# A change to a kernel

A Trainium2 kernel in raw Bass. Each change is traced through the code before it is run; then its result is given, and at the end why.

## The inputs

From the reference program:

~~~python
kernel_name = 'mk_lm_tower_d1_tok_ids1024_r4_afb59c'
~~~

The reference program's inputs, by name, type and shape:

~~~text
x: int32 [8, 512]
L0_tok_embeddings: float32 [8000, 256]
L0_attn_Wk: float32 [256, 256]
L0_attn_bk: float32 [256]
L0_attn_Wq: float32 [256, 256]
L0_attn_bq: float32 [256]
L0_attn_Wv: float32 [256, 256]
L0_attn_bv: float32 [256]
L0_attn_Wbeta: float32 [16, 256]
L0_attn_bbeta: float32 [16]
L0_attn_conv_k: float32 [256, 4]
L0_attn_conv_q: float32 [256, 4]
L0_attn_conv_v: float32 [256, 4]
L0_attn_rms_w: float32 [16]
L0_attn_Wout: float32 [256, 256]
L0_attn_bout: float32 [256]
L0_ffn_router_DE: float32 [256, 8]
L0_ffn_w_in_shared_FD: float32 [512, 256]
L0_ffn_w_out_shared_DF: float32 [256, 512]
L0_ffn_w_swiglu_FD: float32 [512, 256]
L0_ffn_w_in_eDF: float32 [8, 256, 512]
L0_ffn_w_swiglu_eDF: float32 [8, 256, 512]
L0_ffn_w_out_eFD: float32 [8, 512, 256]
~~~

## The kernel

This version passes the check below. Parts that the changes do not touch are left out, as marked.

~~~python
from contextlib import ExitStack
import numpy as np
import concourse.bass as bass
from concourse import mybir
P = 128
B, L, D = 8, 512, 256
H, DH = 16, 16
C = 32
TILES = L // P
NT = B * TILES
CH = P // C
KH = D // P
VOCAB = 8000
E, F = 8, 512
FK = F // P
# ... lines 16 to 21 stand in the diff
U32 = mybir.dt.uint32
ALU = mybir.AluOpType
ACT = mybir.ActivationFunctionType
AX = mybir.AxisListType.X
class Chain:
    def __init__(self, eng, sem, base=0):
        self.eng, self.sem, self.base, self.n = eng, sem, base, 0
    def did(self, ins):
        ins.then_inc(self.sem, 1)
        self.n += 1
        return self.n
    def wait(self, n=None):
        self.eng.wait_ge(self.sem, self.base + (self.n if n is None else n) + 1)
def wait_apart(dve, tick, sem, value):
    dve.wait_ge(sem, value + 1)
    dve.memset(tick, 0.0)
def consts():
    tri = lambda n: n * (n + 1) / 2.0
    p = np.arange(P)
    where, parts, at = {}, [], 0
    def add(name, a):
        nonlocal at
        a = np.asarray(a, np.float64).reshape(P, -1)
        where[name] = (at, a.shape[1])
        parts.append(a)
        at += a.shape[1]
# ... lines 48 to 65 left out
            for t in range(TILES):
                back[:, t, u, m, :] = p[:, None] == (32 * t + H * u + (m * P + p[None, :]) // DH)
    add("to_heads", fwd)
# ... lines 69 to 74 stand in the diff
          where):
    n_dram = nc.dram_tensor("chunk_gram_dram", [B, HP, L, ROW], F32, kind="Internal").ap()
    x_dram = nc.dram_tensor("chunk_inverse_dram", [B, HP, L, ROW], F32, kind="Internal").ap()
    kT_dram = nc.dram_tensor("k_channels_dram", [B, P, KH * L], F32, kind="Internal").ap()
# ... lines 79 to 84 stand in the diff
        def sb(ctx, name, shape, dt=F32):
            return ctx.enter_context(nc.sbuf_tensor(name, shape, dt))
        def ps(ctx, name, shape):
            return ctx.enter_context(nc.psum_tensor(name, shape, F32))
        def sem(ctx, name):
            made.append(ctx.enter_context(nc.semaphore(name)))
            return made[-1]
        def start_at_one():
            with nc.Block() as block:
                @block.sync
                def _(sp):
                    for s in made:
# ... lines 97 to 103 stand in the diff
            return cst[:, a:a + n]
        ident = table("ident")
        headblock = table("headblock")
        with ExitStack() as ctx:
            ids_sb = sb(ctx, "ids_sb", [P, NT], I32)
# ... lines 109 to 118 left out
            xT = sb(ctx, "xT", [P, KH, L])
# ... lines 120 to 130 left out
            neta = sb(ctx, "neta", [P, TILES, H])
            k_tok = sb(ctx, "k_tok", [P, TILES, D])
            v_tok = sb(ctx, "v_tok", [P, TILES, D])
# ... lines 134 to 139 stand in the diff
            p_p = [ps(ctx, f"p_p{i}", [P, L]) for i in range(2)]
            p_g = [ps(ctx, f"p_g{i}", [P, TILES, 2, ROW]) for i in range(4)]
            p_n = [p_g[i][:].rearrange("p t g x -> p (t g x)") for i in range(2)]
# ... lines 143 to 148 stand in the diff
            s_xT = sem(ctx, "xT_ready")
            s_bps = sem(ctx, "beta_summed")
            s_lin = sem(ctx, "beta_biased")
# ... lines 152 to 158 left out
            s_std = sem(ctx, "std_ready")
# ... lines 160 to 178 left out
            CHAIN_A = 6 * (TAPS - 1) + 1 + 2 + 1 + 2 * (C - 1) - 1
            start_at_one()
            with nc.Block() as block:
                @block.sync
                def _(sp):
                    sp.dma_start(ids_sb[:], ids).then_inc(s_ids, 16)
# ... lines 185 to 190 stand in the diff
                        sp.dma_start(qT_dram[b], qT[:].rearrange("p k l -> p (k l)")).then_inc(s_st, 16)
                        sp.wait_ge(s_kt, b * 2 + 3)
                        sp.dma_start(k_dram[b], k_tok[:].rearrange("p t d -> p (t d)")).then_inc(s_st, 16)
                        sp.wait_ge(s_bv, b * 4 + 5)
                        sp.dma_start(bv_dram[b], bv[:].rearrange("p t h u d -> p (t h u d)")).then_inc(s_st, 16)
                        sp.wait_ge(s_inv, b + 1)
                        sp.wait_ge(s_ng, b * 8 + 9)
                        for t in range(TILES):
                            sp.dma_start(n_dram[b, :, t * P:(t + 1) * P, :].rearrange("g p x -> p g x"),
                                         ng[:, t]).then_inc(s_ngst, 16)
                        sp.wait_ge(s_ngst, b * 64 + 65)
                        sp.dma_start(nx[:].rearrange("p i g j -> p (i g j)"),
                                     n_dram[b].rearrange("g (c i) x -> (g c) (i x)", i=C)).then_inc(s_nx, 16)
# ... lines 204 to 213 stand in the diff
                    for t in range(NT):
                        pool.indirect_dma_start(h[:, t, :], None, emb, bass.IndirectOffsetOnAxis(ids_sb[:, t:t + 1].bitcast(U32), 0),
                                                bounds_check=VOCAB - 1, oob_is_err=False).then_inc(s_emb, 16)
                    pool.wait_ge(s_emb, 16 * NT)
                @block.tensor
                def _(pe):
                    pe.wait_ge(s_w, 16 * 6 + 1)
                    with pe.Fori(0, B) as b:
# ... lines 222 to 259 left out
                        for u in range(4):
# ... lines 261 to 266 left out
                            for s in range(4):
                                t, k = 2 * (u % 2) + s // 2, s % 2
                                src = kT[:, k, t * P:(t + 1) * P] if u < 2 else cv[:, 2, k, t * P:(t + 1) * P]
# ... lines 270 to 280 left out
                def _(act):
# ... lines 282 to 284 left out
                    with act.Fori(0, B) as b:
# ... lines 286 to 303 left out
                        for k in range(KH):
                            for e in range(2):
                                a, _n = where["parity"]
                                act.activation(kM[:, k, e, :], kT[:, k, :], ACT.Copy,
                                               scale=cst[:, a + e:a + e + 1]).then_inc(s_km, 1)
# ... lines 309 to 318 left out
                def _(dve):
# ... lines 320 to 333 left out
                    with dve.Fori(0, B) as b:
                        link = Chain(dve, s_chain, b * CHAIN_A)
# ... lines 336 to 343 left out
                        for n in range(6):
# ... lines 345 to 348 left out
                            for j in range(TAPS):
# ... lines 350 to 353 left out
                                else:
                                    link.wait()
                                    ins = dve.scalar_tensor_tensor(cv[:, p, m, :], x, w, cv[:, p, m, :], ALU.mult, ALU.add)
# ... lines 357 to 369 left out
                        for n in range(4):
                            dst = (kT, qT)[n // KH]
# ... lines 372 to 375 left out
                        for u in range(4):
                            t = slice(2 * (u % 2), 2 * (u % 2) + 2)
                            dve.wait_ge(s_kt if u < 2 else s_vt, b * 2 + u % 2 + 2)
                            src = (k_tok if u < 2 else v_tok)[:, t, :].rearrange("p t (h d) -> p t h d", d=DH)
# ... lines 380 to 405 left out
        with ExitStack() as ctx:
# ... lines 407 to 436 left out
            xn = sb(ctx, "xn", [P, D])
            xnT = sb(ctx, "xnT", [P, KH, P])
            score = sb(ctx, "score", [P, E])
# ... lines 440 to 446 stand in the diff
            p_r = ps(ctx, "p_r", [P, L])
            p_acc = ps(ctx, "p_acc", [P, 2, KH, P])
            p_st = [ps(ctx, f"p_st{i}", [P, KH, 2, P]) for i in range(2)]
            p_o = ps(ctx, "p_o", [P, 2, KH, P])
            p_out = ps(ctx, "p_out", [P, L])
            names = ("b_weights", "batch_loaded", "xbd_zeroed", "xbd_loaded0", "xbd_loaded1", "q_masked", "yz_summed", "yz_out",
                     "y_transposed", "yT_ready", "weights_summed", "weights_masked", "state_cleared", "old_reads",
# ... lines 454 to 463 stand in the diff
                def _(sp):
                    for dst, src in ((wout_sb[:], wout), (router_sb[:], router), (bout_sb[:], bout), (rms_sb[:], rms)):
                        sp.dma_start(dst, src).then_inc(S["b_weights"], 16)
                    sp.wait_ge(S["xbd_zeroed"], 2 + 1)
                    with sp.Fori(0, B) as b:
                        sp.wait_ge(S["o_summed"], b * TILES + 1)
                        sp.wait_ge(S["d_summed"], b * TILES + 1)
                        sp.wait_ge(S["q_masked"], b * 4 + 1)
                        for dst, src in ((kT[:].rearrange("p k l -> p (k l)"), kT_dram[b]),
                                         (qT[:].rearrange("p k l -> p (k l)"), qT_dram[b]),
                                         (k_tok[:].rearrange("p t d -> p (t d)"), k_dram[b]),
                                         (bv[:].rearrange("p t h d -> p (t h d)"), bv_dram[b])):
                            sp.dma_start(dst, src).then_inc(S["batch_loaded"], 16)
                        for t in range(TILES):
                            sp.wait_ge(S["yz_summed"], b * TILES + max(t - 1, 0) + 1)
                            for c in range(CH):
                                for g in range(HP):
                                    sp.dma_start(xbd[t % 2][c * C:(c + 1) * C, g, :, c * C:(c + 1) * C],
                                                 x_dram[b, g, t * P + c * C:t * P + (c + 1) * C, :].rearrange(
                                                     "p (e i) -> p e i", e=2)).then_inc(S[f"xbd_loaded{t % 2}"], 16)
                @block.gpsimd
                def _(pool):
                    for i in range(2):
                        pool.memset(xbd[i][:], 0.0).then_inc(S["xbd_zeroed"], 1)
                    pool.wait_ge(S["b_weights"], 64 + 1)
                    with pool.Fori(0, B) as b:
                        def residual(t):
                            pool.wait_ge(S["xn_ready"], b * TILES + t + 1)
                            pool.tensor_tensor(hb[:], h[:, b * TILES + t, :], bout_sb[:], ALU.add).then_inc(S["hb_ready"], 1)
                        for t in range(TILES):
                            if t:
                                residual(t - 1)
                            pool.wait_ge(S["u_ready"], b * NC_BATCH + (t + 1) * CH + 1)
                            pool.wait_ge(S["d_summed"], b * TILES + t + 1)
                            a, _n = where["tri_before"]
                            pool.tensor_tensor(uw[:], u[:], cst[:, a + t:a + t + 1].to_broadcast([P, D]),
                                               ALU.mult).then_inc(S["uw_ready"], 1)
                        residual(TILES - 1)
                @block.tensor
                def _(pe):
                    pe.wait_ge(S["b_weights"], 64 + 1)
                    with pe.Fori(0, B) as b:
                        def tile0(t):
                            return b * TILES + t
# ... lines 508 to 564 left out
                        def new_reads(t):
                            pe.wait_ge(S["od_ready"], tile0(t) + 2)
                            pe.wait_ge(S["weights_masked"], tile0(t) * 4 + 5)
                            for hd in range(H):
                                ins = pe.matmul(p_o[:, 0, hd // 8, (hd % 8) * DH:(hd % 8 + 1) * DH], st[t % 2][:, hd, :],
                                                u[:, hd * DH:(hd + 1) * DH], start=False, stop=(hd == H - 1),
                                                skip_group_check=True)
# ... lines 572 to 581 left out
                            pe.wait_ge(S["score_copied"], tile0(t) + 1)
# ... lines 583 to 590 left out
                        def route(t):
                            pe.wait_ge(S["xnT_ready"], tile0(t) + 2)
                            for k in range(KH):
                                ins = pe.matmul(p_out[:, D:D + E], xnT[:, k, :], router_sb[:, k, :], start=(k == 0), stop=(k == KH - 1))
                            ins.then_inc(S["scored"], 1)
# ... lines 596 to 637 left out
                def _(act):
                    act.wait_ge(S["b_weights"], 64 + 1)
                    with act.Fori(0, B) as b:
                        def tile0(t):
                            return b * TILES + t
# ... lines 643 to 653 left out
                        def od_out(t):
# ... lines 655 to 657 left out
                            act.activation(od[:], p_o[:, 1, :, :].rearrange("p k l -> p (k l)"), ACT.Copy,
                                           scale=cst[:, a + t:a + t + 1]).then_inc(S["od_ready"], 1)
# ... lines 660 to 663 left out
                            act.wait_ge(S["oms_ready"], tile0(t) + 2)
                            act.activation(orms[:], oms[:], ACT.Sqrt).then_inc(S["orms_ready"], 1)
                        def row_sqrt(t):
                            act.wait_ge(S["var_ready"], tile0(t) + 2)
                            act.activation(std[:], rstd[:], ACT.Sqrt).then_inc(S["std_ready"], 1)
                        def oT_out(t):
                            act.wait_ge(S["o_transposed"], tile0(t) + 2)
                            act.activation(oT[:].rearrange("p k l -> p (k l)"), p_tr[:, 0:D], ACT.Copy,
                                           scale=rms_sb[:, 0:1]).then_inc(S["oT_ready"], 1)
# ... lines 673 to 680 left out
                        for k in range(KH):
                            for e in range(2):
                                a, _n = where["parity"]
                                act.activation(qM[:, k, e, :], qT[:, k, :], ACT.Copy,
                                               scale=cst[:, a + e:a + e + 1]).then_inc(S["q_masked"], 1)
# ... lines 686 to 698 left out
                        head_sqrt(TILES - 1)
                        oT_out(TILES - 1)
# ... lines 701 to 708 stand in the diff
                    with dve.Fori(0, B) as b:
                        link = Chain(dve, S["vector_chain_b"], b * CHAIN_B)
                        def tile0(t):
                            return b * TILES + t
                        def update(t, c):
# ... lines 714 to 720 left out
                            dve.tensor_tensor(u[r, :], z_tok[t % 2][r, :], p_r[r, 0:D], ALU.subtract).then_inc(S["u_ready"], 1)
                            dve.wait_ge(S["w_summed"], n + 2)
                            dve.tensor_tensor(w_bd[:], p_acc[:, 0], headblock.unsqueeze(1).to_broadcast([P, KH, P]),
                                              ALU.mult).then_inc(S["w_ready"], 1)
# ... lines 725 to 743 left out
                            dve.tensor_scalar(oms[:], oms[:], 1.0 / DH, 1e-6, ALU.mult, ALU.add).then_inc(S["oms_ready"], 1)
                            dve.wait_ge(S["orms_ready"], tile0(t) + 2)
# ... lines 746 to 749 left out
                        def residual_norm(t):
# ... lines 751 to 755 left out
                            wait_apart(dve, tick[:], link.sem, link.base + link.n)
                            link.did(dve.bn_stats(stats[:], hh))
                            wait_apart(dve, tick[:], link.sem, link.base + link.n)
                            link.did(dve.bn_aggr(mv[:], stats[:]))
                            link.wait()
                            dve.tensor_scalar(rstd[:], mv[:, 1:2], 1e-5, None, ALU.add).then_inc(S["var_ready"], 1)
                            dve.wait_ge(S["std_ready"], tile0(t) + 2)
                            link.did(dve.reciprocal(rstd[:], std[:]))
                            link.wait()
                            dve.tensor_scalar(xn[:], hh, mv[:, 0:1], rstd[:, 0:1], ALU.subtract, ALU.mult).then_inc(S["xn_ready"], 1)
# ... lines 766 to 773 stand in the diff
                            wait_apart(dve, tick[:], link.sem, link.base + link.n)
                            link.did(dve.max_index(best_at[:], best[:], score[:]))
# ... lines 776 to 785 stand in the diff
                        dve.memset(d_bd[:], 0.0).then_inc(S["state_cleared"], 1)
                        for n in range(4):
                            mask(0, n)
                        for t in range(TILES):
# ... lines 790 to 805 left out
                            dve.tensor_tensor(d_bd[:], p_acc[:, 1], headblock.unsqueeze(1).to_broadcast([P, KH, P]),
                                              ALU.mult).then_inc(S["d_ready"], 1)
# ... lines 808 to 810 left out
                            if last:
                                copy_score(t - 1)
                                gate(t - 1)
                        head_norm(TILES - 1)
                        residual_norm(TILES - 1)
# ... lines 816 to 928 stand in the diff
def kernel(**inputs):
    import concourse.bacc as _bacc
    from concourse.bass_utils import run_bass_kernel_spmd as _run
    x = {k: np.asarray(v) for k, v in inputs.items()}
# ... lines 933 to 935 left out
    arrays = {
# ... lines 937 to 946 left out
        "rms": np.tile(x[a + "rms_w"], P // DH).reshape(P, 1),
# ... lines 948 to 960 left out
~~~

## The check

Each version is built for the chip and then run in the instruction-level simulator with its race detector on. The run must end, and the outputs must be finite and agree with the reference within bounds. A version can fail by a data race, a semaphore race, a deadlock, NaN or inf, wrong values, a read of memory that it has not written, or a refusal by the build. The simulator fills memory that was never written with NaN and refuses most reads of bytes that still belong to an earlier tile.

## Change 1, to the kernel above

~~~diff
--- before.py
+++ after.py
@@ -16,6 +16,8 @@
 TAPS = 4
 HP = H // 2
 NC_BATCH = L // C
+TOP = 2
+SLOTS = TOP * B * L // P + E - 1
 ROW = 2 * C
 F32 = mybir.dt.float32
 I32 = mybir.dt.int32
@@ -69,6 +71,10 @@
     add("to_channels", back)
     k = np.arange(C)
     add("unit", np.broadcast_to((k[:, None, None] == k[None, None, :]) * np.ones((1, 2, 1)), (P, C, 2, C)))
+    add("before", p[:, None] < p[None, :])
+    add("ones", np.ones((P, P)))
+    add("slot", np.broadcast_to(np.arange(SLOTS) * P, (P, SLOTS)))
+    add("zeros_nt", np.zeros((P, NT)))
     add("experts", np.broadcast_to(np.arange(E), (P, E)))
     return np.concatenate(parts, 1).astype(np.float32), where
 def build(nc, ids, emb, wqkv, wbeta, wout, router, conv_w, qkv_b, bbeta, bout, rms, const, w_in, w_sw, w_out, out,
@@ -79,6 +85,8 @@
     qT_dram = nc.dram_tensor("q_channels_dram", [B, P, KH * L], F32, kind="Internal").ap()
     k_dram = nc.dram_tensor("k_tokens_dram", [B, P, TILES * D], F32, kind="Internal").ap()
     bv_dram = nc.dram_tensor("beta_kv_dram", [B, P, TILES * 2 * D], F32, kind="Internal").ap()
+    xs_dram = nc.dram_tensor("slots_in_dram", [(SLOTS + 1) * P, D], F32, kind="Internal").ap()
+    ys_dram = nc.dram_tensor("slots_out_dram", [SLOTS * P, D], F32, kind="Internal").ap()
     xn_dram = nc.dram_tensor("ffn_input_dram", [NT, P, D], F32, kind="Internal").ap()
     made = []
     with ExitStack() as top:
@@ -97,7 +105,8 @@
                         sp.sem_inc(s, 1)
             made.clear()
         h = sb(top, "h", [P, NT, D])
-        gates = sb(top, "gates", [P, NT, E])
+        picks = sb(top, "picks", [P, NT, TOP, E])
+        best_score = sb(top, "best_score", [P, NT, TOP])
         cst = sb(top, "cst", [P, const.shape[1]])
         def table(name):
             a, n = where[name]
@@ -134,6 +143,7 @@
             bv = sb(ctx, "bv", [P, TILES, H, 2, DH])
             ng = sb(ctx, "ng", [P, TILES, HP, ROW])
             nx = sb(ctx, "nx", [P, C, 2, C])
+            zero = sb(ctx, "zero", [P, 8, D])
             xt = sb(ctx, "xt", [P, C, 2, C])
             prod = sb(ctx, "prod", [P, (C - 1) * 2 * (C - 1)])
             p_t = [ps(ctx, f"p_t{i}", [P, L]) for i in range(2)]
@@ -143,6 +153,8 @@
             s_ids, s_w, s_zero = (sem(ctx, n) for n in ("ids_in", "weights_in", "h_zeroed"))
             s_emb = ctx.enter_context(nc.semaphore("embedded"))
             s_pad = sem(ctx, "pad_zeroed")
+            s_zero0 = sem(ctx, "zero_ready")
+            s_slots = sem(ctx, "slots_zeroed")
             s_chain = sem(ctx, "vector_chain_a")
             s_xhat = sem(ctx, "xhat_ready")
             s_xtr = sem(ctx, "x_transposed")
@@ -185,6 +197,10 @@
                     for dst, src in ((cst[:], const), (wqkv_sb[:], wqkv), (wbeta_sb[:], wbeta), (conv_sb[:], conv_w),
                                      (qkvb_sb[:], qkv_b), (bbeta_sb[:], bbeta)):
                         sp.dma_start(dst, src).then_inc(s_w, 16)
+                    sp.wait_ge(s_zero0, 2)
+                    with sp.Fori(0, (SLOTS + 1) // 8) as n:
+                        sp.dma_start(xs_dram[bass.ds(n * (8 * P), 8 * P), :].rearrange("(p g) d -> p g d", g=8),
+                                     zero[:]).then_inc(s_slots, 16)
                     with sp.Fori(0, B) as b:
                         sp.wait_ge(s_nrm, b * 4 + 5)
                         sp.dma_start(kT_dram[b], kT[:].rearrange("p k l -> p (k l)")).then_inc(s_st, 16)
@@ -204,10 +220,12 @@
                         sp.wait_ge(s_inv, b + 2)
                         sp.dma_start(x_dram[b].rearrange("g (c i) x -> (g c) (i x)", i=C),
                                      xt[:].rearrange("p i g j -> p (i g j)")).then_inc(s_xst, 16)
+                    sp.wait_ge(s_slots, 16 * ((SLOTS + 1) // 8) + 1)
                     sp.wait_ge(s_st, 64 * B + 1)
                     sp.wait_ge(s_xst, 16 * B + 1)
                 @block.gpsimd
                 def _(pool):
+                    pool.memset(zero[:], 0.0).then_inc(s_zero0, 1)
                     pool.memset(h[:], 0.0).then_inc(s_zero, 1)
                     pool.wait_ge(s_zero, 1 + 1)
                     pool.wait_ge(s_ids, 16 + 1)
@@ -440,7 +458,6 @@
             best = sb(ctx, "best", [P, 8])
             best_at = sb(ctx, "best_at", [P, 8], U32)
             best_f = sb(ctx, "best_f", [P, 2])
-            pick = sb(ctx, "pick", [P, E])
             tick = sb(ctx, "tick", [P, 1])
             p_yz = ps(ctx, "p_yz", [P, H, 2 * DH])
             p_tr = ps(ctx, "p_tr", [P, L])
@@ -454,10 +471,9 @@
                      "od_ready", "r_summed", "u_ready", "w_summed", "w_ready", "uw_ready", "d_summed", "d_ready",
                      "o_summed", "o_ready", "o_squared", "on_ready", "o_transposed", "oT_ready", "out_projected",
                      "hb_ready", "xn_ready", "xn_stored", "xn_transposed", "xnT_ready", "scored", "score_copied",
-                     "oms_ready", "orms_ready", "var_ready", "std_ready", "all_scored", "all_sigmoid", "picked", "vector_chain_b")
+                     "oms_ready", "orms_ready", "var_ready", "std_ready", "vector_chain_b")
             S = {n: sem(ctx, "b_" + n) for n in names}
             CHAIN_B = TILES * (2 + 4 + 5)
-            scores = sb(ctx, 'scores', [P, NT, E])
             start_at_one()
             with nc.Block() as block:
                 @block.sync
@@ -701,8 +717,6 @@
                         row_sqrt(TILES - 1)
                         xnT_out(TILES - 1)
                     act.wait_ge(S["xn_stored"], 16 * NT + 1)
-                    act.wait_ge(S["all_scored"], NT + 1)
-                    act.activation(scores[:], scores[:], ACT.Sigmoid).then_inc(S["all_sigmoid"], 1)
                 @block.vector
                 def _(dve):
                     dve.wait_ge(S["b_weights"], 64 + 1)
@@ -766,8 +780,6 @@
                         def copy_score(t):
                             dve.wait_ge(S["scored"], tile0(t) + 2)
                             dve.tensor_copy(score[:], p_out[:, D:D + E]).then_inc(S["score_copied"], 1)
-                            dve.wait_ge(S["score_copied"], tile0(t) + 2)
-                            dve.tensor_copy(scores[:, b * TILES + t, :], score[:]).then_inc(S["all_scored"], 1)
                         def gate(t):
                             wait_apart(dve, tick[:], S["score_copied"], tile0(t) + 1)
                             link.did(dve.max(best[:], score[:]))
@@ -776,10 +788,10 @@
                             link.wait()
                             link.did(dve.tensor_copy(best_f[:], best_at[:, 0:2]))
                             link.wait()
-                            link.did(dve.tensor_scalar(pick[:], table("experts"), best_f[:, 0:1], None, ALU.is_equal))
-                            link.wait()
-                            link.did(dve.scalar_tensor_tensor(gates[:, b * TILES + t, :], table("experts"), best_f[:, 1:2],
-                                                              pick[:], ALU.is_equal, ALU.add))
+                            for k in range(TOP):
+                                link.did(dve.tensor_scalar(picks[:, b * TILES + t, k, :], table("experts"), best_f[:, k:k + 1],
+                                                           None, ALU.is_equal))
+                            dve.tensor_copy(best_score[:, b * TILES + t, :], best[:, 0:TOP])
                         dve.wait_ge(S["old_reads"], b * TILES + 1)
                         dve.wait_ge(S["r_summed"], b * NC_BATCH + 1)
                         dve.memset(w_bd[:], 0.0)
@@ -816,113 +828,343 @@
                         copy_score(TILES - 1)
                         gate(TILES - 1)
                         assert link.n == CHAIN_B, link.n
-                    dve.wait_ge(S["all_sigmoid"], 1 + 1)
-                    dve.wait_ge(S["vector_chain_b"], B * CHAIN_B + 1)
-                    dve.tensor_tensor(gates[:], gates[:], scores[:], ALU.mult).then_inc(S["picked"], 1)
-                    dve.wait_ge(S["picked"], 1 + 1)
         with ExitStack() as ctx:
-            NE = E + 1
-            wi = sb(ctx, "wi", [P, NE, KH, F])
-            ws = sb(ctx, "ws", [P, NE, KH, F])
-            wo = sb(ctx, "wo", [P, NE, FK, D])
-            xn = sb(ctx, "xn_c", [P, D])
-            xnT = sb(ctx, "xnT_c", [P, KH, P])
-            act_sb = [sb(ctx, f"act{i}", [P, F]) for i in range(2)]
+            SHARED = E
+            HALF = NT // 2
+            wi = sb(ctx, "wi", [P, E + 1, KH, F])
+            ws = sb(ctx, "ws", [P, E + 1, KH, F])
+            wo = sb(ctx, "wo", [P, E + 1, FK, D])
+            x_in = [sb(ctx, f"x_in{i}", [P, D]) for i in range(2)]
+            xT = [sb(ctx, f"xT_c{i}", [P, KH, P]) for i in range(2)]
+            silu = [sb(ctx, f"silu{i}", [P, F]) for i in range(2)]
             hid = [sb(ctx, f"hid{i}", [P, F]) for i in range(2)]
             hidT = [sb(ctx, f"hidT{i}", [P, FK, P]) for i in range(2)]
-            gate1 = sb(ctx, "gate1", [P, NE])
-            res = sb(ctx, "res", [P, D])
-            p_i = [ps(ctx, f"p_i{i}", [P, F]) for i in range(2)]
-            p_s = [ps(ctx, f"p_s{i}", [P, F]) for i in range(2)]
-            p_h = [ps(ctx, f"p_h{i}", [P, FK, P]) for i in range(2)]
+            y_sb = [sb(ctx, f"y_sb{i}", [P, D]) for i in range(2)]
+            rows = [sb(ctx, f"rows{i}", [P, 2, TOP, D]) for i in range(2)]
+            at = [sb(ctx, f"at{i}", [P, 2, TOP], U32) for i in range(2)]
+            x_rows = sb(ctx, "x_rows", [P, 4, D])
+            gate = sb(ctx, "gate", [P, NT, TOP])
+            slot_of = sb(ctx, "slot_of", [P, NT, TOP], U32)
+            expert_of = sb(ctx, "expert_of", [P, SLOTS], I32)
+            count = sb(ctx, "count", [P, NT, E])
+            total = sb(ctx, "total", [P, NT, E])
+            upto = sb(ctx, "upto", [P, E, NT])
+            place = sb(ctx, "place", [P, NT, E])
+            chosen = sb(ctx, "chosen", [P, NT, TOP, E])
+            slot_f = sb(ctx, "slot_f", [P, NT, TOP])
+            padded_i = sb(ctx, "padded_i", [P, E], I32)
+            padded = sb(ctx, "padded", [P, E])
+            end = sb(ctx, "end", [P, E])
+            base = sb(ctx, "base", [P, E])
+            past = sb(ctx, "past", [P, SLOTS, E])
+            past_n = sb(ctx, "past_n", [P, SLOTS])
+            tick = sb(ctx, "tick_c", [P, 1])
             p_x = ps(ctx, "p_x", [P, KH, P])
+            p_i = ps(ctx, "p_i", [P, F])
+            p_s = ps(ctx, "p_s", [P, F])
+            p_h = ps(ctx, "p_h", [P, FK, P])
             p_y = ps(ctx, "p_y", [P, D])
-            names = ("w", "x", "xtr", "xT", "up", "silu", "hid", "htr", "hidT", "down", "gate", "res", "out", "one")
-            S = {n: sem(ctx, "c_" + n) for n in names}
+            p_c = ps(ctx, "p_c", [P, 2, NT * E])
+            s_w = sem(ctx, "c_weights")
+            s_w_shared = sem(ctx, "c_weights_shared")
+            FFN = ("x_loaded0", "x_loaded1", "x_turned", "xT_ready", "mid_summed", "sw_summed", "silu_ready", "hid_ready",
+                   "hid_turned", "hidT_ready", "y_summed", "y_out")
+            def turn_x(pe, S, c, i, pair):
+                pe.wait_ge(S[f"x_loaded{i}"], pair * 16 + 17)
+                pe.wait_ge(S["xT_ready"], c + 1)
+                for k in range(KH):
+                    ins = pe.transpose(p_x[:, k, :], x_in[i][:, k * P:(k + 1) * P], ident)
+                ins.then_inc(S["x_turned"], 1)
+            def up_mid(pe, S, c, i, e):
+                pe.wait_ge(S["xT_ready"], c + 2)
+                pe.wait_ge(S["silu_ready"], c + 1)
+                for k in range(KH):
+                    ins = pe.matmul(p_i[:], xT[i][:, k, :], wi[:, e, k, :], start=(k == 0), stop=(k == KH - 1))
+                ins.then_inc(S["mid_summed"], 1)
+            def up_sw(pe, S, c, i, e):
+                pe.wait_ge(S["hid_ready"], c + 1)
+                for k in range(KH):
+                    ins = pe.matmul(p_s[:], xT[i][:, k, :], ws[:, e, k, :], start=(k == 0), stop=(k == KH - 1))
+                ins.then_inc(S["sw_summed"], 1)
+            def turn_hid(pe, S, c, i):
+                pe.wait_ge(S["hid_ready"], c + 2)
+                pe.wait_ge(S["hidT_ready"], c + 1)
+                for f in range(FK):
+                    ins = pe.transpose(p_h[:, f, :], hid[i][:, f * P:(f + 1) * P], ident)
+                ins.then_inc(S["hid_turned"], 1)
+            def down(pe, S, c, i, e):
+                pe.wait_ge(S["hidT_ready"], c + 2)
+                pe.wait_ge(S["y_out"], c + 1)
+                for f in range(FK):
+                    ins = pe.matmul(p_y[:], hidT[i][:, f, :], wo[:, e, f, :], start=(f == 0), stop=(f == FK - 1))
+                ins.then_inc(S["y_summed"], 1)
+            def xT_out(act, S, c, i):
+                act.wait_ge(S["x_turned"], c + 2)
+                act.copy(xT[i][:], p_x[:]).then_inc(S["xT_ready"], 1)
+            def silu_out(act, S, c, i):
+                act.wait_ge(S["mid_summed"], c + 2)
+                act.activation(silu[i][:], p_i[:], ACT.Silu).then_inc(S["silu_ready"], 1)
+            def hidT_out(act, S, c, i):
+                act.wait_ge(S["hid_turned"], c + 2)
+                act.copy(hidT[i][:], p_h[:]).then_inc(S["hidT_ready"], 1)
+            def hid_out(dve, S, c, i):
+                dve.wait_ge(S["silu_ready"], c + 2)
+                dve.wait_ge(S["sw_summed"], c + 2)
+                dve.tensor_tensor(hid[i][:], p_s[:], silu[i][:], ALU.mult).then_inc(S["hid_ready"], 1)
+            def shared_pe(pe, S, c):
+                turn_x(pe, S, c, 0, c // 2 if isinstance(c, int) else S["pair"])
+                turn_x(pe, S, c + 1, 1, S["pair"])
+                up_mid(pe, S, c, 0, SHARED)
+                up_sw(pe, S, c, 0, SHARED)
+                up_mid(pe, S, c + 1, 1, SHARED)
+                turn_hid(pe, S, c, 0)
+                up_sw(pe, S, c + 1, 1, SHARED)
+                down(pe, S, c, 0, SHARED)
+                turn_hid(pe, S, c + 1, 1)
+                down(pe, S, c + 1, 1, SHARED)
+            def shared_act(act, S, c):
+                xT_out(act, S, c, 0)
+                xT_out(act, S, c + 1, 1)
+                silu_out(act, S, c, 0)
+                silu_out(act, S, c + 1, 1)
+                hidT_out(act, S, c, 0)
+                hidT_out(act, S, c + 1, 1)
+            def shared_add(dve, S, c, t):
+                dve.wait_ge(S["y_summed"], c + 2)
+                dve.tensor_tensor(h[:, t, :], p_y[:], h[:, t, :], ALU.add).then_inc(S["y_out"], 1)
+            def pool_step(pool):
+                return pool.tensor_tensor(tick[:], tick[:], tick[:], ALU.mult)
+            S = {n: sem(ctx, "c1_" + n) for n in FFN + ("counted", "chain", "gates_ready", "rows_in", "rows_ready", "scattered_set", "ticking",
+                                                        "routed")}
+            s_scat = [ctx.enter_context(nc.semaphore(f"scattered{i}")) for i in range(2)]
             start_at_one()
             with nc.Block() as block:
                 @block.sync
                 def _(sp):
                     for dst, src in ((wi, w_in), (ws, w_sw), (wo, w_out)):
-                        for e in range(NE):
-                            sp.dma_start(dst[:, e], src[e]).then_inc(S["w"], 16)
-                    with sp.Fori(0, NT) as t:
-                        sp.wait_ge(S["xtr"], t + 1)
-                        sp.dma_start(xn[:], xn_dram[t]).then_inc(S["x"], 16)
-                        sp.wait_ge(S["res"], t + 2)
-                        sp.dma_start(out[t], res[:]).then_inc(S["out"], 16)
-                    sp.wait_ge(S["out"], 16 * NT + 1)
+                        sp.dma_start(dst[:, SHARED], src[SHARED]).then_inc(s_w_shared, 16)
+                    with sp.Fori(0, NT // 4) as j:
+                        sp.wait_ge(S["x_turned"], j * 2 + 1)
+                        for i in range(2):
+                            sp.dma_start(x_in[i][:], xn_dram[j * 2 + i]).then_inc(S[f"x_loaded{i}"], 16)
+                        sp.wait_ge(S["rows_ready"], j * 2 + 1)
+                        sp.dma_start(x_rows[:], xn_dram[bass.ds(j * 4, 4)].rearrange("t p d -> p t d")).then_inc(S["rows_in"], 16)
                 @block.tensor
                 def _(pe):
-                    pe.wait_ge(S["w"], 16 * 3 * NE + 1)
-                    with pe.Fori(0, NT) as t:
-                        pe.wait_ge(S["x"], t * 16 + 17)
-                        for k in range(KH):
-                            ins = pe.transpose(p_x[:, k, :], xn[:, k * P:(k + 1) * P], ident)
-                        ins.then_inc(S["xtr"], 1)
-                        pe.wait_ge(S["xT"], t + 2)
-                        for s in range(NE + 2):
-                            if s < NE:
-                                if s >= 2:
-                                    pe.wait_ge(S["silu"], t * NE + s - 1 + 1)
-                                    pe.wait_ge(S["hid"], t * NE + s - 1 + 1)
-                                else:
-                                    pe.wait_ge(S["hid"], t * NE + 1)
-                                for w, p in ((wi, p_i), (ws, p_s)):
-                                    for k in range(KH):
-                                        ins = pe.matmul(p[s % 2][:], xnT[:, k, :], w[:, s, k, :], start=(k == 0), stop=(k == KH - 1))
-                                    ins.then_inc(S["up"], 1)
-                            if 1 <= s <= NE:
-                                e = s - 1
-                                pe.wait_ge(S["hid"], t * NE + e + 2)
-                                pe.wait_ge(S["hidT"], t * NE + max(e - 1, 0) + 1)
-                                for f in range(FK):
-                                    ins = pe.transpose(p_h[e % 2][:, f, :], hid[e % 2][:, f * P:(f + 1) * P], ident)
-                                ins.then_inc(S["htr"], 1)
-                            if s >= 2:
-                                e = s - 2
-                                if e == 0:
-                                    pe.wait_ge(S["res"], t + 1)
-                                pe.wait_ge(S["hidT"], t * NE + e + 2)
-                                for f in range(FK):
-                                    ins = pe.matmul(p_y[:], hidT[e % 2][:, f, :], wo[:, e, f, :], start=(e == 0 and f == 0),
-                                                    stop=(e == NE - 1 and f == FK - 1))
-                                ins.then_inc(S["down"], 1)
+                    pe.wait_ge(S["counted"], 2)
+                    for n, what in enumerate(("before", "ones")):
+                        ins = pe.matmul(p_c[:, n, :], table(what), count[:].rearrange("p t e -> p (t e)"), start=(n == 0),
+                                        stop=True, skip_group_check=True)
+                    ins.then_inc(S["counted"], 1)
+                    pe.wait_ge(s_w_shared, 49)
+                    with pe.Fori(0, NT // 4) as j:
+                        shared_pe(pe, {**S, "pair": j}, j * 2)
                 @block.scalar
                 def _(act):
-                    with act.Fori(0, NT) as t:
-                        act.wait_ge(S["gate"], t + 2)
-                        act.wait_ge(S["xtr"], t + 2)
-                        act.wait_ge(S["down"], t * NE + 1)
-                        act.copy(xnT[:], p_x[:]).then_inc(S["xT"], 1)
-                        for s in range(NE + 1):
-                            if s < NE:
-                                act.wait_ge(S["up"], (t * NE + s) * 2 + 2)
-                                act.wait_ge(S["hid"], t * NE + max(s - 1, 0) + 1)
-                                act.activation(act_sb[s % 2][:], p_i[s % 2][:], ACT.Silu,
-                                               scale=gate1[:, s:s + 1]).then_inc(S["silu"], 1)
-                            if s >= 1:
-                                e = s - 1
-                                act.wait_ge(S["htr"], t * NE + e + 2)
-                                act.wait_ge(S["down"], t * NE + max(e - 1, 0) + 1)
-                                act.copy(hidT[e % 2][:], p_h[e % 2][:]).then_inc(S["hidT"], 1)
+                    act.activation(gate[:], best_score[:], ACT.Sigmoid).then_inc(S["gates_ready"], 1)
+                    for dst, src in ((wi, w_in), (ws, w_sw), (wo, w_out)):
+                        for e in range(E):
+                            act.dma_start(dst[:, e], src[e]).then_inc(s_w, 16)
+                    with act.Fori(0, NT // 4) as j:
+                        shared_act(act, S, j * 2)
                 @block.vector
                 def _(dve):
-                    dve.memset(gate1[:, E:NE], 1.0).then_inc(S["one"], 1)
-                    dve.wait_ge(S["one"], 1 + 1)
-                    with dve.Fori(0, NT) as t:
-                        dve.wait_ge(S["silu"], t * NE + 1)
-                        dve.tensor_copy(gate1[:, 0:E], gates[:, t, :]).then_inc(S["gate"], 1)
-                        dve.wait_ge(S["gate"], t + 2)
-                        for e in range(NE):
-                            dve.wait_ge(S["silu"], t * NE + e + 2)
-                            dve.wait_ge(S["up"], (t * NE + e) * 2 + 3)
-                            dve.wait_ge(S["htr"], t * NE + max(e - 1, 0) + 1)
-                            dve.scalar_tensor_tensor(hid[e % 2][:], p_s[e % 2][:], gate1[:, e:e + 1], act_sb[e % 2][:],
-                                                     ALU.mult, ALU.mult).then_inc(S["hid"], 1)
-                        dve.wait_ge(S["down"], t * NE + NE + 1)
-                        dve.wait_ge(S["out"], t * 16 + 1)
-                        dve.tensor_tensor(res[:], p_y[:], h[:, t, :], ALU.add).then_inc(S["res"], 1)
+                    link = Chain(dve, S["chain"])
+                    dve.tensor_tensor(count[:], picks[:, :, 0, :], picks[:, :, 1, :], ALU.add).then_inc(S["counted"], 1)
+                    dve.wait_ge(S["counted"], 3)
+                    link.did(dve.tensor_copy(total[:].rearrange("p t e -> p (t e)"), p_c[:, 1, :]))
+                    link.wait()
+                    for e in range(E):
+                        link.did(dve.tensor_tensor_scan(upto[:, e, :], total[:, :, e], table("zeros_nt"), 0.0, ALU.add, ALU.add))
+                    link.wait()
+                    link.did(dve.tensor_scalar(padded_i[:], upto[:, :, NT - 1], float(P - 1), None, ALU.add))
+                    link.wait()
+                    link.did(dve.tensor_scalar(padded_i[:], padded_i[:], 7, 7, ALU.arith_shift_right, ALU.logical_shift_left))
+                    link.wait()
+                    link.did(dve.tensor_copy(padded[:], padded_i[:]))
+                    link.wait()
+                    link.did(dve.tensor_tensor_scan(end[:], padded[:], table("zeros_nt")[:, 0:E], 0.0, ALU.add, ALU.add))
+                    link.wait()
+                    link.did(dve.tensor_tensor(base[:], end[:], padded[:], ALU.subtract))
+                    link.did(dve.tensor_tensor(place[:], upto[:].rearrange("p e t -> p t e"), total[:], ALU.subtract))
+                    link.wait()
+                    link.did(dve.tensor_tensor(place[:], place[:], base[:].unsqueeze(1).to_broadcast([P, NT, E]), ALU.add))
+                    link.wait()
+                    link.did(dve.tensor_tensor(place[:].rearrange("p t e -> p (t e)"), p_c[:, 0, :],
+                                               place[:].rearrange("p t e -> p (t e)"), ALU.add))
+                    link.wait()
+                    for k in range(TOP):
+                        link.did(dve.tensor_tensor(chosen[:, :, k, :], picks[:, :, k, :], place[:], ALU.mult))
+                    link.wait()
+                    link.did(dve.tensor_reduce(slot_f[:], chosen[:], AX, ALU.add))
+                    link.wait()
+                    link.did(dve.tensor_copy(slot_of[:], slot_f[:]))
+                    link.did(dve.tensor_tensor(past[:], table("slot").unsqueeze(2).to_broadcast([P, SLOTS, E]),
+                                               end[:].unsqueeze(1).to_broadcast([P, SLOTS, E]), ALU.is_ge))
+                    link.wait()
+                    link.did(dve.tensor_reduce(past_n[:], past[:], AX, ALU.add))
+                    link.wait()
+                    link.did(dve.tensor_scalar(past_n[:], past_n[:], float(E - 1), None, ALU.min))
+                    link.wait()
+                    link.did(dve.tensor_copy(expert_of[:], past_n[:]))
+                    link.wait()
+                    dve.wait_ge(S["gates_ready"], 2)
+                    with dve.Fori(0, NT // 4) as j:
+                        def scatter_rows(q):
+                            if q == 0:
+                                dve.wait_ge(S["rows_in"], j * 16 + 17)
+                            dve.wait_ge(S["scattered_set"], j * 2 + q + (0 if q else 1))
+                            dve.tensor_copy(at[q][:], slot_of[:, bass.ds(j * 4 + q * 2, 2), :]).then_inc(S["routed"], 1)
+                            for t in range(2):
+                                for k in range(TOP):
+                                    ins = dve.tensor_scalar(rows[q][:, t, k, :], x_rows[:, 2 * q + t, :],
+                                                            gate[:, j * 4 + 2 * q + t, k:k + 1], None, ALU.mult)
+                            ins.then_inc(S["rows_ready"], 1)
+                        scatter_rows(0)
+                        hid_out(dve, S, j * 2, 0)
+                        scatter_rows(1)
+                        hid_out(dve, S, j * 2 + 1, 1)
+                        for i in range(2):
+                            shared_add(dve, S, j * 2 + i, j * 2 + i)
+                @block.gpsimd
+                def _(pool):
+                    pool.memset(tick[:], 0.0).then_inc(S["ticking"], 1)
+                    pool.wait_ge(S["ticking"], 2)
+                    with pool.Fori(0, NT // 4) as j:
+                        for q in range(2):
+                            pool.wait_ge(S["routed"], j * 2 + q + 2)
+                            pool.wait_ge(S["rows_ready"], j * 2 + q + 2)
+                            pool_step(pool)
+                            for t in range(2):
+                                for k in range(TOP):
+                                    pool.indirect_dma_start(xs_dram, bass.IndirectOffsetOnAxis(at[q][:, t, k:k + 1], 0),
+                                                            rows[q][:, t, k, :], None).then_inc(s_scat[q], 16)
+                        for q in range(2):
+                            pool.wait_ge(s_scat[q], j * 64 + 64)
+                            pool_step(pool).then_inc(S["scattered_set"], 1)
+            S = {n: sem(ctx, "c2_" + n) for n in FFN + ("y_stored0", "y_stored1")}
+            start_at_one()
+            with nc.Block() as block:
+                @block.sync
+                def _(sp):
+                    for i in range(2):
+                        sp.dma_start(x_in[i][:], xs_dram[i * P:(i + 1) * P, :]).then_inc(S[f"x_loaded{i}"], 16)
+                    def store_y(c, i):
+                        sp.wait_ge(S["y_out"], c + 2)
+                        sp.dma_start(ys_dram[bass.ds(c * P, P), :], y_sb[i][:]).then_inc(S[f"y_stored{i}"], 16)
+                    with sp.Fori(0, SLOTS // 2) as j:
+                        for i in range(2):
+                            s = j * 2 + 1 + i
+                            sp.wait_ge(S["x_turned"], s + 1)
+                            sp.dma_start(x_in[i][:], xs_dram[bass.ds((s + 1) * P, P), :]).then_inc(S[f"x_loaded{i}"], 16)
+                            store_y(s - 1, i)
+                    store_y(SLOTS - 1, 0)
+                    for i in range(2):
+                        sp.wait_ge(S[f"y_stored{i}"], 16 * ((SLOTS + 1 - i) // 2) + 1)
+                        sp.wait_ge(S[f"x_loaded{i}"], 16 * (SLOTS // 2 + 1) + 1)
+                @block.tensor
+                def _(pe):
+                    pe.wait_ge(s_w, 16 * 3 * E + 1)
+                    def expert(s):
+                        return pe.value_load(expert_of[0:1, bass.ds(s, 1)], min_val=0, max_val=E - 1)
+                    turn_x(pe, S, 0, 0, 0)
+                    first = expert(0)
+                    up_mid(pe, S, 0, 0, first)
+                    up_sw(pe, S, 0, 0, first)
+                    turn_x(pe, S, 1, 1, 0)
+                    with pe.Fori(0, SLOTS // 2) as j:
+                        for i in range(2):
+                            s, now, old = j * 2 + 1 + i, (1 + i) % 2, i
+                            e = expert(s)
+                            up_mid(pe, S, s, now, e)
+                            turn_hid(pe, S, s - 1, old)
+                            up_sw(pe, S, s, now, e)
+                            turn_x(pe, S, s + 1, old, j + 1)
+                            down(pe, S, s - 1, old, expert(s - 1))
+                    turn_hid(pe, S, SLOTS - 1, 0)
+                    down(pe, S, SLOTS - 1, 0, expert(SLOTS - 1))
+                @block.scalar
+                def _(act):
+                    xT_out(act, S, 0, 0)
+                    silu_out(act, S, 0, 0)
+                    xT_out(act, S, 1, 1)
+                    with act.Fori(0, SLOTS // 2) as j:
+                        for i in range(2):
+                            s, now, old = j * 2 + 1 + i, (1 + i) % 2, i
+                            silu_out(act, S, s, now)
+                            hidT_out(act, S, s - 1, old)
+                            xT_out(act, S, s + 1, old)
+                    hidT_out(act, S, SLOTS - 1, 0)
+                @block.vector
+                def _(dve):
+                    def y_out(c, i, pair):
+                        dve.wait_ge(S["y_summed"], c + 2)
+                        dve.wait_ge(S[f"y_stored{i}"], pair * 16 + 1)
+                        dve.tensor_copy(y_sb[i][:], p_y[:]).then_inc(S["y_out"], 1)
+                    hid_out(dve, S, 0, 0)
+                    with dve.Fori(0, SLOTS // 2) as j:
+                        for i in range(2):
+                            s, now, old = j * 2 + 1 + i, (1 + i) % 2, i
+                            hid_out(dve, S, s, now)
+                            y_out(s - 1, old, j)
+                    y_out(SLOTS - 1, 0, SLOTS // 2)
+            S = {n: sem(ctx, "c3_" + n) for n in FFN + ("routed", "rows_used", "added", "out_ready", "stored")}
+            s_gath = [ctx.enter_context(nc.semaphore(f"gathered{i}")) for i in range(2)]
+            start_at_one()
+            with nc.Block() as block:
+                @block.sync
+                def _(sp):
+                    with sp.Fori(0, NT // 4) as j:
+                        sp.wait_ge(S["x_turned"], j * 2 + 1)
+                        for i in range(2):
+                            sp.dma_start(x_in[i][:], xn_dram[HALF + j * 2 + i]).then_inc(S[f"x_loaded{i}"], 16)
+                        for q in range(2):
+                            sp.wait_ge(S["out_ready"], j * 2 + q + 2)
+                            sp.dma_start(out[bass.ds(j * 4 + 2 * q, 2)].rearrange("t p d -> p t d"),
+                                         h[:, bass.ds(j * 4 + 2 * q, 2), :]).then_inc(S["stored"], 16)
+                    sp.wait_ge(S["stored"], 16 * NT // 2 + 1)
+                @block.tensor
+                def _(pe):
+                    with pe.Fori(0, NT // 4) as j:
+                        shared_pe(pe, {**S, "pair": j}, j * 2)
+                @block.scalar
+                def _(act):
+                    with act.Fori(0, NT // 4) as j:
+                        shared_act(act, S, j * 2)
+                @block.vector
+                def _(dve):
+                    with dve.Fori(0, NT // 4) as j:
+                        def route(q):
+                            dve.wait_ge(S["rows_used"], j * 2 + q + 1)
+                            dve.tensor_copy(at[q][:], slot_of[:, bass.ds(j * 4 + q * 2, 2), :]).then_inc(S["routed"], 1)
+                        def join(q):
+                            dve.wait_ge(s_gath[q], j * 64 + 64)
+                            tiles = h[:, bass.ds(j * 4 + 2 * q, 2), :]
+                            dve.tensor_tensor(rows[q][:, :, 0, :], rows[q][:, :, 0, :], rows[q][:, :, 1, :],
+                                              ALU.add).then_inc(S["added"], 1)
+                            dve.wait_ge(S["added"], j * 2 + q + 2)
+                            dve.wait_ge(S["y_out"], j * 2 + 3)
+                            dve.tensor_tensor(tiles, rows[q][:, :, 0, :], tiles, ALU.add).then_inc(S["out_ready"], 1)
+                        for q in range(2):
+                            dve.tensor_copy(at[q][:], slot_of[:, bass.ds(j * 4 + q * 2, 2), :]).then_inc(S["routed"], 1)
+                        for i in range(2):
+                            hid_out(dve, S, j * 2 + i, i)
+                        for i in range(2):
+                            shared_add(dve, S, j * 2 + i, HALF + j * 2 + i)
+                        for q in range(2):
+                            join(q)
+                @block.gpsimd
+                def _(pool):
+                    with pool.Fori(0, NT // 4) as j:
+                        for q in range(2):
+                            pool.wait_ge(S["out_ready"], j * 2 + 1)
+                            pool.wait_ge(S["routed"], j * 2 + q + 2)
+                            pool_step(pool)
+                            for t in range(2):
+                                for k in range(TOP):
+                                    pool.indirect_dma_start(rows[q][:, t, k, :], None, ys_dram,
+                                                            bass.IndirectOffsetOnAxis(at[q][:, t, k:k + 1], 0)
+                                                            ).then_inc(s_gath[q], 16)
 def lay_out(a):
     k, n = a.shape
     return np.ascontiguousarray(a.reshape(k // P, P, n).transpose(1, 0, 2))
~~~

### Trace

**Step 1, inventory.**
- Constants: `TOP = 2`, `SLOTS = 2*8*512//128 + 7 = 71`. New tables `before`, `ones`, `slot`, `zeros_nt`, 359 columns.
- DRAM: `xs_dram` has 72*128 rows, `ys_dram` 71*128.
- Top level: `gates` goes; `picks` and `best_score` come.
- Phase A: `zero` (8 KiB), `s_zero0`, `s_slots`, nine zeroing DMAs.
- Phase B: `pick`, `scores` and the semaphores `all_scored`, `all_sigmoid`, `picked` go. `gate` writes one-hot picks and the two best scores.
- Phase C: replaced by three blocks: route, scatter and shared tiles 0..15; 71 expert slots; gather and shared tiles 16..31. PSUM is `p_x, p_i, p_s, p_h, p_y, p_c`.

**Step 2, zeroing.** The DMA waits `s_zero0 >= 2`, and `pool.memset(zero[:], 0.0).then_inc(s_zero0, 1)` supplies it from 1. Trips n=0..8 cover 9*1024 = 9216 = 72*128 rows. The closing wait is 16*9+1 = 145, the full total. All of `xs_dram`, row block 71 included, is written before any scatter.

**Step 3, phase B chain.** Does `CHAIN_B` still hold? The old gate did max, max_index, copy, pick, gates: 5. The new one does max, max_index, copy and two picks: 5. The constant stands. The removed wait on `score_copied` is covered: `wait_apart(..., S["score_copied"], tile0(t) + 1)` waits tile0+2 before `score` is read. `best_f` is waited before the picks, and `best` was waited before `best_score` copies it. The removed final waits guarded only the removed multiply. `best_score` is read in the next block, after the block boundary that already carries `h` across.

**Step 4, routing arithmetic.** `before` as stationary gives, for output m, the sum over k<m: earlier tokens in the tile. `ones` gives tile totals. The first matmul has start=True, the second start=False on disjoint columns of one 2 KiB tensor. The Trainium skill's PSUM page says the first flag clears the whole bank's bits, so the second overwrites. The scan gives inclusive sums over tiles; `upto - total` is exclusive. (n+127)>>7<<7 pads each expert; `end - padded` is its base. Worst padded slots: 16384 assignments fill at most 71 tiles? Take T = 8192/128*... corrected in the next step.

**Step 5, correction of the count.** B*L = 4096 tokens, two picks each: 8192 assignments, 64 full tiles, plus at most 7 extra tiles over 8 experts: 71. Row indices stay below 9088. `past` counts the experts whose end is at or below s*128, clamped to 7; that is the owner. Empty slots carry zero rows, so their outputs are finite and never gathered. Every read of a fresh DVE result in this section follows `link.wait()`, the shift on `padded_i` and both in-place writes of `place` included. Values stay below 2^24.

**Step 6, scatter handshake.** `s_scat[q]` is not in `made`, so it starts at 0; four DMAs give 64, matching `j*64 + 64`. `scattered_set` is 1 at first and 2j+1 after j trips. DVE waits j*2+1 for q=0 and j*2+1+0 for q=1: j=0 gives 1,1; j=3 gives 7,7; j=7 gives 15,15. So `at` and `rows` are rewritten only after both groups landed. Pool waits `routed` and `rows_ready` at 2j+q+2, exact. `x_rows` reloads at `rows_ready >= 2j+1`, when all earlier reads are done. Destinations are distinct, so no row repeats.

**Step 7, `pool_step`.** It reads and writes `tick` with no wait on the previous step, while the initial memset is waited through `ticking`. Could that be a same-engine race? The Trainium skill's GPSIMD page asks for a wait when a different core wrote the partitions; each core handles its own 16 partitions here and finishes its share first. On the chip the access is ordered. Whether the detector is stricter is not shown; a risk stays.

**Step 8, shared pipeline.** PE order: turn c, turn c+1, mid c, sw c, mid c+1, turn_hid c, sw c+1, down c, turn_hid c+1, down c+1. `p_x` is guarded by `xT_ready >= c+1`, `p_i` by silu, `p_s` by hid, `p_h` by hidT, `p_y` by `y_out`. `xT[0]` is rewritten after turn_x(c+2), behind up_sw(c) in PE order. `silu[0]` at c+2 follows mid(c+2), behind turn_hid(c+1), which waited for hid(c+1). ACT's order xT, xT, silu, silu, hidT, hidT needs nothing that PE holds back. No cycle.

**Step 9, expert block.** j=0: s=1, load tile 2 into `x_in[0]` at `x_turned >= 2`, when tile 0 was turned. PE's turn of tile 2 waits `x_loaded0 >= 33` = 1+32. Middle, j=17, i=1: s=36, tile 37 into `x_in[1]`, wait 18*16+17 = 305 = 1+16*19. Last, j=34, i=1: s=70, tile 71, in range. SP loads tile s+1 before it waits for y(s-1), and PE turns s+1 before down(s-1): no cycle. `y_stored` finals are 36 and 35 stores; `x_loaded` 36 each: all agree. `y_out(70, 0, 35)` waits 561, after 35 stores. Weights come through `s_w >= 385` = 24*16+1, separate from `s_w_shared >= 49`.

**Step 10, gather block.** `rows[q]` is refilled at `out_ready >= 2j+1`, after both joins of the earlier trip. `at[q]` is rewritten after `s_gath[q] >= 64j` was waited in `join`. `join` touches tiles 4j..4j+3 and needs the shared term; trip j has added through 17+2j, and at j=7 that is 31. `y_out >= 2j+3` orders the last add. Stores: 16*16+1 = 257, as waited.

**Step 11, space and operands.** Phase C: weights 110592 bytes, pipeline buffers 18432, `rows` 8192, `x_rows` 4096, the small ones about 10 KB; `h`, `picks` and `best_score` add 35072. The width of `cst` rests on lines left out, so the total cannot be formed; it is not slack. `p_x` is 1 KiB and stands ahead of the 2 KiB `p_i`; if the allocator does not round to a bank, `p_i` would straddle two. The Trainium skill does not say how the allocator places it. `gate[:, j*4+..., k:k+1]` is a pointer scalar at a runtime offset, with no printed rule against it. Pool compute operands are all in SBUF.

**Step 12, weighing.** No count, index or ordering in the printed lines fails. Remaining risks are a build refusal over space or bank placement, then a strict detector on `tick`. The riskiest new access is the reuse of `rows[q]` and `at[q]` under in-flight scatters, closed by `dve.wait_ge(S["scattered_set"], ...)` behind `pool.wait_ge(s_scat[q], j * 64 + 64)`. The forecast is a pass.

Verdict before the run: it passes the check (chance of passing: 70 in 100).

### Result

The version failed with a data race.

~~~text
RaceCondition: Single-core race (core 0)
READ(tick_c) without proper synchronization with prior op WRITE(tick_c) which is Pool instruction #114, but this READ is only synchronized with Pool instructions through #113.
Prior Instruction I-3820 :  PL TensorTensor wait:S[c1_rows_ready]>=R[Pool_tmp_3816] out=[dt.float32@tick_c_set:[[1, 128], [1, 1]]] in=[dt.float32@tick_c_set:[[1, 128], [1, 1]], dt.float32@tick_c_set:[[1, 128], [1, 1]]] op=AluOpType.mult 
Current Instruction I-3837 :  PL TensorTensor wait:S[c1_rows_ready]>=R[Pool_tmp_3833] out=[dt.float32@tick_c_set:[[1, 128], [1, 1]]] in=[dt.float32@tick_c_set:[[1, 128], [1, 1]], dt.float32@tick_c_set:[[1, 128], [1, 1]]] op=AluOpType.mult 
~~~

## Trying a fix

Step 7 names this fault: `pool_step` rereads `tick` without a completion wait. The message's WRITE is Pool #114, the READ I-3837, synchronized only through #113. Every step must wait for its predecessor; chaining covers the opening, closing and gather steps while keeping `pool_step`.

~~~diff
--- before.py
+++ after.py
@@ -1034,6 +1034,8 @@
                         for q in range(2):
                             pool.wait_ge(S["routed"], j * 2 + q + 2)
+                            pool.wait_ge(S["ticking"], j * 2 + q + 2)
+                            pool.wait_ge(S["scattered_set"], j * 2 + 1)
                             pool.wait_ge(S["rows_ready"], j * 2 + q + 2)
-                            pool_step(pool)
+                            pool_step(pool).then_inc(S["ticking"], 1)
                             for t in range(2):
                                 for k in range(TOP):
@@ -1041,4 +1043,6 @@
                                                             rows[q][:, t, k, :], None).then_inc(s_scat[q], 16)
                         for q in range(2):
+                            pool.wait_ge(S["ticking"], j * 2 + 4)
+                            pool.wait_ge(S["scattered_set"], j * 2 + q + 1)
                             pool.wait_ge(s_scat[q], j * 64 + 64)
                             pool_step(pool).then_inc(S["scattered_set"], 1)
@@ -1109,5 +1113,5 @@
                             y_out(s - 1, old, j)
                     y_out(SLOTS - 1, 0, SLOTS // 2)
-            S = {n: sem(ctx, "c3_" + n) for n in FFN + ("routed", "rows_used", "added", "out_ready", "stored")}
+            S = {n: sem(ctx, "c3_" + n) for n in FFN + ("routed", "rows_used", "added", "out_ready", "stored", "ticking")}
             s_gath = [ctx.enter_context(nc.semaphore(f"gathered{i}")) for i in range(2)]
             start_at_one()
@@ -1159,6 +1163,7 @@
                         for q in range(2):
                             pool.wait_ge(S["out_ready"], j * 2 + 1)
+                            pool.wait_ge(S["ticking"], j * 2 + q + 1)
                             pool.wait_ge(S["routed"], j * 2 + q + 2)
-                            pool_step(pool)
+                            pool_step(pool).then_inc(S["ticking"], 1)
                             for t in range(2):
                                 for k in range(TOP):
~~~

After the memset `ticking` is 2; opening steps wait 2j+2 and 2j+3, closing steps wait 2j+4. `scattered_set` links the closing pair and the next trip. The gather chain starts at 1 and waits 2j+q+1. Each wait names a completed predecessor, so no cycle arises. One semaphore is added. The main remaining risk is a later fault, such as scatter overlap or the expert loop, not reached before. Chance of passing: 72 in 100.

The patched version passed the check.

The run confirms that the patched version passes; it was not run on a chip. The patch cures the fault by making repeated `pool_step` calls wait for completion. It carries waits that add no order: in the opening q=1 step, the wait on `scattered_set` at `j * 2 + 1` repeats the q=0 wait. The chained waits themselves serve the check: on the chip each core already keeps its own order on `tick`. Pool gives up letting its cores run ahead between chained steps. The gather hunk was not tested alone.

## Why change 1 failed

The deciding rule comes from the message: Pool queue order does not count as synchronization, even for an in-place operand. Before the change the last phase had no Pool block and no `tick_c`, so nothing repeated there.

For the reported pair only the checker objects. Both operands cover the same 128 partitions from start 0, and each core finishes its share before its next instruction. `tick` is a dummy that no result uses.

The trace in hindsight. Step 7 reached the right line, asking whether the unwaited `pool_step` could be "a same-engine race", and then let it go with "Whether the detector is stricter is not shown; a risk stays". Step 12 ranked it last, behind space, and its sentence "No count, index or ordering in the printed lines fails" was false under this check. The forecast of a pass leaned on per-core order on the chip. The printed code pointed the other way: the kernel waits for its own Pool memset through `ticking`, phase A waits `s_zero` after a Pool memset before Pool DMAs, and the Vector code puts `link.wait()` or `wait_apart` before dependent reads. A helper with a self-read and no wait or drain that covers its previous call's completion breaks that discipline on its second call.

Step 7's account of the chip stands for this pair. The counts rechecked hold: 359 columns, 71 slots, 305 at the middle trip, 561 before the last `y_out`, 257 for the stores. Step 11's concerns about space and bank placement were not borne out: the patched version leaves the SBUF and PSUM declarations alone and passes.

To carry over. When a Pool instruction reads bytes that an earlier Pool instruction wrote, a repeat of the same instruction included, require a wait or a drain that covers the earlier one's completion, directly or through a semaphore that is raised after that completion. Waits on Vector or DMA semaphores that say nothing of that completion do not satisfy the race detector, even where each Q7 core keeps its own order.
